# A change to a kernel

A Trainium2 kernel in Tile for eight cores. Each change is traced through the code before it is run; then its result is given, and at the end why.

## The inputs

From the reference program:

~~~python
kernel_name = 'mk_adj_ffn_d1_adj_r2_6ab273'
~~~

The reference program's inputs, by name, type and shape, before any split over the cores:

~~~text
x: bfloat16 [1354, 256]
adj: bfloat16 [1354, 1354]
L0_gnn_Wq: bfloat16 [256, 256]
L0_gnn_bq: bfloat16 [256]
L0_gnn_Wk: bfloat16 [256, 256]
L0_gnn_bk: bfloat16 [256]
L0_gnn_Wv: bfloat16 [256, 256]
L0_gnn_bv: bfloat16 [256]
L0_ffn_router_w: bfloat16 [256, 8]
L0_ffn_w1: bfloat16 [8, 256, 1024]
L0_ffn_b1: bfloat16 [8, 1024]
L0_ffn_w2: bfloat16 [8, 1024, 256]
L0_ffn_b2: bfloat16 [8, 256]
L0_ffn_gamma: bfloat16 [8, 256]
L0_ffn_beta: bfloat16 [8, 256]
~~~

## The kernel

This version passes the check below.

~~~python
import concourse.bass as bass
from concourse import mybir
from concourse.replica_groups import get_cc_xor_peer_info
AF = mybir.ActivationFunctionType
OP = mybir.AluOpType
AX = mybir.AxisListType
BF = mybir.dt.bfloat16
F32 = mybir.dt.float32
U32 = mybir.dt.uint32
ET = mybir.EngineType
N, D, F, E = 1354, 256, 1024, 8
NT = 11
TC = 170
HB = 85
C = 64
def input_shard_spec():
    return {}
def kernel(tc, ins, outs):
    nc = tc.nc
    with tc.sbuf_pool(name="sb", bufs=1) as sb, tc.psum_pool(name="ps", bufs=1) as ps:
        with tc.manual_schedule(engines={ET.PE, ET.DVE, ET.Activation, ET.Pool, ET.SP}):
            res, every = body(tc, nc, ins, sb, ps)
        gather(tc, nc, res, every, outs[0])
def gather(tc, nc, res, every, out):
    for h in range(2):
        nc.sync.dma_start(out=out[h * HB:(h + 1) * HB, :], in_=res[h][:])
    dup = 8 * TC - N
    with tc.collective(replica_groups=[list(range(8))], shared_outs=[t[:] for t in every], sems=2) as cc:
        for arm in tc.SwitchCoreId([ET.Pool], n=256):
            rank = arm.logical % 8
            if rank:
                to = get_cc_xor_peer_info(arm.logical, rank, node_id_4=arm.node_id_4)
                for h in range(2):
                    cc.remote_dma(every[h][:, rank - 1, :], res[h][:], remote_sem=cc.sems[h],
                                  pid=to.peer_pid, routing_id=to.peer_routing_id, dma_engine_mask=to.peer_dma_mask)
            else:
                inc = sum(get_cc_xor_peer_info(arm.logical + r, r, node_id_4=arm.node_id_4).peer_dma_mask.bit_count()
                          for r in range(1, 8))
                cc.wait_entry_barrier(synchronizes=[])
                for h in range(2):
                    cc.wait_inc(cc.sems[h], inc, acquire=[every[h][:]])
    rows = out[TC:7 * TC, :].rearrange("(r h p) d -> h p r d", h=2, p=HB)
    nc.sync.dma_start(out=rows[0], in_=every[0][:, :6, :])
    nc.scalar.dma_start(out=out[7 * TC:N - HB, :], in_=every[0][dup:, 6, :])
    nc.sync.dma_start(out=rows[1], in_=every[1][:, :6, :])
    nc.scalar.dma_start(out=out[N - HB:, :], in_=every[1][:, 6, :])
def body(tc, nc, ins, sb, ps):
    V, S, G, T = nc.vector, nc.scalar, nc.gpsimd, nc.tensor
    def st(shape, dt=F32, name=None, bufs=1):
        return sb.tile(shape, dt, name=name, tag=name, bufs=bufs)
    nbuf = {"A": 2, "B": 4, "C": 1, "D": 1}
    def pt(tag, dt=F32):
        w = 512 if dt == F32 else 1024
        return ps.tile([128, w], dt, name="ps_" + tag + ("f" if dt == F32 else "h"), tag=tag, bufs=nbuf[tag])
    x_sb = st([128, NT, D], BF, "x_sb")
    adj = st([HB, 2, NT * 128], BF, "adj")
    xo = st([HB, 2, D], BF, "xo")
    wq = st([128, 2, D], BF, "wq")
    wk = st([128, 2, D], BF, "wk")
    wv = st([128, 2, D], BF, "wv")
    ones = st([128, 512], BF, "ones")
    V.memset(ones[:], 1.0)
    V.memset(x_sb[64:128, NT - 1, :], 0.0)
    idf = st([128, 128], F32, "idf")
    G.memset(idf[:], 0.0)
    G.affine_select(out=idf[:], in_=idf[:], compare_op=OP.not_equal, fill=1.0, base=0,
                    pattern=[[-1, 128]], channel_multiplier=1)
    G.memset(adj[:, :, N:], -1e30)
    def ldx(a, b):
        nc.sync.dma_start(out=x_sb[:, a:b, :], in_=ins["x"][a * 128:b * 128, :].rearrange("(t p) d -> p t d", p=128))
    ldx(0, 2)
    ldx(2, 5)
    ldx(5, 8)
    S.preload_act_table_set("natural_log_exp_and_others")
    S.dma_start(out=x_sb[:, 8:10, :], in_=ins["x"][1024:1280, :].rearrange("(t p) d -> p t d", p=128))
    S.dma_start(out=x_sb[:N - 1280, 10, :], in_=ins["x"][1280:N, :])
    pid = nc.sync.partition_id()
    start = nc.s_assert_within(pid * TC - (pid // 7) * (8 * TC - N), 0, N - TC,
                                skip_runtime_bounds_check_because="pid is in range(8)")
    nc.sync.dma_start(out=xo[:], in_=ins["x"][bass.ds(start, TC), :].rearrange("(h p) d -> p h d", p=HB))
    nc.sync.dma_start(out=wk[:], in_=ins["L0_gnn_Wk"].rearrange("(t p) d -> p t d", p=128))
    nc.sync.dma_start(out=wq[:], in_=ins["L0_gnn_Wq"].rearrange("(t p) d -> p t d", p=128))
    nc.sync.dma_start(out=adj[:, :, :N], in_=ins["adj"][bass.ds(start, TC), :].rearrange("(h p) j -> p h j", p=HB))
    rw = st([128, 2, E], BF, "rw")
    S.dma_start(out=rw[:], in_=ins["L0_ffn_router_w"].rearrange("(t p) e -> p t e", p=128))
    rows = st([64, 128], BF, "rows")
    S.dma_start(out=rows[:], in_=ins["L0_ffn_b1"].rearrange("e (t p) -> (e t) p", p=128))
    S.dma_start(out=wv[:], in_=ins["L0_gnn_Wv"].rearrange("(t p) d -> p t d", p=128))
    w1, w2 = [], []
    for e in range(E):
        w1.append(st([128, 2, F], BF, f"w1_{e}"))
        w2.append(st([128, 8, D], BF, f"w2_{e}"))
        nc.sync.dma_start(out=w1[e][:], in_=ins["L0_ffn_w1"][e].rearrange("(t p) f -> p t f", p=128))
        nc.sync.dma_start(out=w2[e][:], in_=ins["L0_ffn_w2"][e].rearrange("(t p) d -> p t d", p=128))
    epa = st([128, 1], F32, "epa")
    V.memset(epa[:], 1e-5)
    epb = st([128, 1], F32, "epb")
    V.memset(epb[:], 1e-6)
    onf = st([128, 128], F32, "onf")
    G.memset(onf[:], 1.0)
    idb = st([128, 128], BF, "idb")
    V.tensor_copy(out=idb[:], in_=idf[:])
    id2 = st([HB, HB], BF, "id2")
    V.tensor_scalar(out=id2[:], in0=idf[:HB, :HB], scalar1=2.0, scalar2=None, op0=OP.mult)
    nid = st([HB, HB], F32, "nid")
    V.tensor_scalar(out=nid[:], in0=idf[:HB, :HB], scalar1=-1.0, scalar2=None, op0=OP.mult)
    bqc = st([128, 2], BF, "bqc")
    G.dma_start(out=bqc[:], in_=ins["L0_gnn_bq"].rearrange("(t p) -> p t", p=128))
    bvc = st([128, 2], BF, "bvc")
    G.dma_start(out=bvc[:], in_=ins["L0_gnn_bv"].rearrange("(t p) -> p t", p=128))
    bv = st([1, D], BF, "bv")
    G.dma_start(out=bv[:], in_=ins["L0_gnn_bv"].rearrange("(o d) -> o d", o=1))
    acc = pt("D")
    wb = [acc]
    def W(n, cols=512):
        for _ in range(n):
            T.matmul(out=wb[0][:, :cols], lhsT=ones[:, :128], rhs=ones[:, :cols], start=True, stop=True,
                     skip_group_check=True)
    def rstd(o, var, eps):
        S.activation(out=o, in_=var, func=AF.Ln, bias=eps)
        S.activation(out=o, in_=o, func=AF.Exp, scale=-0.5)
    class LN:
        def __init__(self, src, n, parts, name):
            self.src, self.n, self.parts = src, n, parts
            self.bs = st([parts, n, 6], F32, name + "_bs")
            self.mv = st([parts, n, 2], F32, name + "_mv")
            self.rs = st([parts, n], F32, name + "_rs")
            self.nm = st([parts, n], F32, name + "_nm")
        def stat(self, *idx):
            for i in idx:
                V.bn_stats(out=self.bs[:, i, :], in_=self.src[:, i, :])
        def aggr(self):
            for i in range(self.n):
                V.bn_aggr(out=self.mv[:, i, :], in_=self.bs[:, i, :])
        def stats(self):
            self.stat(*range(self.n))
            self.aggr()
        def rstd(self):
            rstd(self.rs[:], self.mv[:, :, 1], epa[:self.parts, :])
        def nmr(self):
            G.tensor_tensor(out=self.nm[:], in0=self.mv[:, :, 0], in1=self.rs[:], op=OP.mult)
            G.tensor_scalar(out=self.nm[:], in0=self.nm[:], scalar1=-1.0, scalar2=None, op0=OP.mult)
        def norm(self, eng, out, i):
            if eng == "A":
                S.activation(out=out, in_=self.src[:, i, :], func=AF.Identity, bias=self.nm[:, i:i + 1],
                             scale=self.rs[:, i:i + 1])
            else:
                (V if eng == "V" else G).tensor_scalar(out=out, in0=self.src[:, i, :], scalar1=self.mv[:, i, 0:1],
                                                       scalar2=self.rs[:, i:i + 1], op0=OP.subtract, op1=OP.mult)
    xn = st([128, NT, D], BF, "xn")
    xnT = st([128, 2, NT * 128], BF, "xnT")
    lg0 = LN(x_sb[:, 0:5, :], 5, 128, "ln0")
    lg1 = LN(x_sb[:, 5:8, :], 3, 128, "ln1")
    lg2 = LN(x_sb[:, 8:11, :], 3, 128, "ln2")
    lgo = LN(xo, 2, HB, "lno")
    xno = st([HB, 2, D], BF, "xno")
    xnoT = st([128, 2, TC], BF, "xnoT")
    def norm(lg, a, i, eng):
        lg.norm(eng, xn[:, a + i, :], i)
    def tr(a, n):
        p = pt("A", BF)
        for i in range(n):
            for dt in range(2):
                T.transpose(out=p[:, dt * 512 + i * 128:dt * 512 + (i + 1) * 128],
                            in_=xn[:, a + i, dt * 128:(dt + 1) * 128], identity=idb[:])
        return p
    def ev(p, a, n, eng):
        o = xnT[:, :, a * 128:(a + n) * 128]
        i = p[:].rearrange("p (t j) -> p t j", t=2)[:, :, :n * 128]
        V.tensor_copy(out=o, in_=i) if eng == "V" else S.copy(out=o, in_=i)
    W(8)
    lg0.stats()
    lg1.stat(0)
    lgo.stats()
    lg0.rstd()
    lg0.nmr()
    norm(lg0, 0, 3, "G")
    W(4)
    gm = st([128, 2, D], BF, "gm")
    pg = pt("C")
    for dt in range(2):
        for ot in range(2):
            T.matmul(out=pg[:, dt * D:(dt + 1) * D], lhsT=wq[:, ot, dt * 128:(dt + 1) * 128], rhs=wk[:, ot, :],
                     start=(ot == 0), stop=(ot == 1))
    pc = pt("B")
    for dt in range(2):
        T.matmul(out=pc[:, 0:E], lhsT=ones[:, :128], rhs=rw[:, dt, :], start=(dt == 0), stop=(dt == 1))
    T.matmul(out=pc[:, 64:128], lhsT=rows[:], rhs=idb[:64, :64], start=True, stop=True)
    for dt in range(2):
        for ot in range(2):
            T.matmul(out=pc[:, 16 + dt:17 + dt], lhsT=wk[:, ot, dt * 128:(dt + 1) * 128],
                     rhs=bqc[:, ot:ot + 1], start=(ot == 0), stop=(ot == 1))
    W(2)
    lg1.stat(1, 2)
    lg1.aggr()
    norm(lg0, 0, 1, "A")
    lgo.rstd()
    S.mul(out=gm[:], in_=pg[:].rearrange("p (t d) -> p t d", t=2), mul=1.0 / 16)
    for h in range(2):
        lgo.norm("V", xno[:, h, :], h)
    norm(lg0, 0, 0, "V")
    norm(lg0, 0, 2, "V")
    lg1.rstd()
    lg1.nmr()
    norm(lg1, 5, 0, "G")
    norm(lg0, 0, 4, "A")
    p = pt("C", BF)
    for h in range(2):
        for dt in range(2):
            T.transpose(out=p[:, dt * 256 + h * 86:dt * 256 + h * 86 + HB],
                        in_=xno[:, h, dt * 128:(dt + 1) * 128], identity=idb[:HB, :HB])
    for h in range(2):
        V.tensor_copy(out=xnoT[:, :, h * HB:(h + 1) * HB],
                      in_=p[:, :512].rearrange("p (t i) -> p t i", t=2)[:, :, h * 86:h * 86 + HB])
    p0 = tr(0, 2)
    ev(p0, 0, 2, "A")
    p1 = tr(2, 2)
    ev(p1, 2, 2, "A")
    W(1, 256)
    lg2.stat(0)
    rwc = st([128, 2, E], F32, "rwc")
    rwp = st([128, 2, 2, E], BF, "rwp")
    kb = st([128, 2], F32, "kb")
    V.tensor_scalar(out=kb[:], in0=pc[:, 16:18], scalar1=1.0 / 16, scalar2=None, op0=OP.mult)
    for dt in range(2):
        V.scalar_tensor_tensor(out=rwc[:, dt, :], in0=pc[:, 0:E], scalar=-1.0 / D, in1=rw[:, dt, :],
                               op0=OP.mult, op1=OP.add)
    bcol = st([128, 64], F32, "bcol")
    S.copy(out=bcol[:], in_=pc[:, 64:128])
    tT = st([128, 2, TC], BF, "tT")
    ptt = [pt("C"), pt("B")]
    for dt2 in range(2):
        for dt in range(2):
            T.matmul(out=ptt[dt2][:, :TC], lhsT=gm[:, dt, dt2 * 128:(dt2 + 1) * 128],
                     rhs=xnoT[:, dt, :], start=(dt == 0), stop=(dt == 1))
    V.tensor_scalar(out=tT[:, 0, :], in0=ptt[0][:, :TC], scalar1=kb[:, 0:1], scalar2=None, op0=OP.add)
    S.activation(out=tT[:, 1, :], in_=ptt[1][:, :TC], func=AF.Identity, bias=kb[:, 1:2])
    norm(lg1, 5, 1, "V")
    norm(lg1, 5, 2, "A")
    lg2.stat(1, 2)
    lg2.aggr()
    lg2.rstd()
    lg2.nmr()
    groups = [(0, 3), (3, 6), (6, 9), (9, 11)]
    sc = []
    mx4 = st([128, 4, TC], F32, "mx4")
    def sadj(b):
        t0, t1 = groups[b]
        p = pt("B")
        sc.append(p)
        for t in range(t0, t1):
            o = (t - t0) * TC
            for h in range(2):
                T.matmul(out=p[:, o + h * HB:o + (h + 1) * HB], lhsT=adj[:, h, t * 128:(t + 1) * 128], rhs=id2[:],
                         start=(t == t0 and h == 0), stop=False)
    def scores(b):
        t0, t1 = groups[b]
        for t in range(t0, t1):
            o = (t - t0) * TC
            for dt in range(2):
                T.matmul(out=sc[b][:, o:o + TC], lhsT=xnT[:, dt, t * 128:(t + 1) * 128], rhs=tT[:, dt, :],
                         start=False, stop=(t == t1 - 1 and dt == 1))
    def smax(b):
        t0, t1 = groups[b]
        V.tensor_reduce(out=mx4[:, b, :], in_=sc[b][:, :(t1 - t0) * TC].rearrange("p (t i) -> p i t", i=TC),
                        axis=AX.X, op=OP.max)
    def mmax(b, eng):
        eng.tensor_tensor(out=mx4[:, 0, :], in0=mx4[:, 0, :], in1=mx4[:, b, :], op=OP.max)
    for b in range(3):
        sadj(b)
    scores(0)
    p2 = tr(4, 2)
    ev(p2, 4, 2, "V")
    p3 = tr(6, 2)
    ev(p3, 6, 2, "A")
    smax(0)
    norm(lg2, 8, 2, "G")
    norm(lg2, 8, 0, "V")
    norm(lg2, 8, 1, "A")
    sadj(3)
    W(1)
    scores(1)
    p4 = tr(8, 2)
    ev(p4, 8, 2, "A")
    smax(1)
    mmax(1, V)
    p5 = tr(10, 1)
    ev(p5, 10, 1, "A")
    W(1)
    scores(2)
    smax(2)
    mmax(2, V)
    scores(3)
    smax(3)
    mmax(3, V)
    G.tensor_copy(out=rwp[:, :, 0, :], in_=rwc[:])
    G.tensor_tensor(out=rwp[:, :, 1, :], in0=rwc[:], in1=rwp[:, :, 0, :], op=OP.subtract)
    b1r = st([128, E, 128], BF, "b1r")
    G.memset(b1r[:], 0.0)
    G.dma_start(out=b1r[0:4, :, :], in_=ins["L0_ffn_b1"][:, :F // 2].rearrange("e (t p) -> t e p", p=128))
    gam = st([E, D], BF, "gam")
    G.dma_start(out=gam[:], in_=ins["L0_ffn_gamma"][:, :])
    rows2 = st([16, 128], BF, "rows2")
    G.dma_start(out=rows2[:], in_=ins["L0_ffn_b2"].rearrange("e (t p) -> (e t) p", p=128))
    bet = st([E, D], BF, "bet")
    G.dma_start(out=bet[:], in_=ins["L0_ffn_beta"][:, :])
    eq = st([128, 4, 128], BF, "eq")
    G.affine_select(out=eq[:], in_=ones[:, :].rearrange("p (q r) -> p q r", q=4), compare_op=OP.is_ge, fill=0.0,
                    base=0, pattern=[[128, 4], [1, 128]], channel_multiplier=-C)
    G.affine_select(out=eq[:], in_=eq[:], compare_op=OP.is_ge, fill=0.0, base=C - 1,
                    pattern=[[-128, 4], [-1, 128]], channel_multiplier=C)
    tri = st([HB, HB], BF, "tri")
    G.affine_select(out=tri[:], in_=ones[:HB, :HB], compare_op=OP.is_ge, fill=0.0, base=0,
                    pattern=[[1, HB]], channel_multiplier=-1)
    ioe = st([HB, E], F32, "ioe")
    G.iota(ioe[:], pattern=[[1, E]], base=0, channel_multiplier=0, allow_small_or_imprecise_dtypes=True)
    iot = st([HB, C, E], BF, "iot")
    G.iota(iot[:], pattern=[[1, C], [0, E]], base=1, channel_multiplier=0, allow_small_or_imprecise_dtypes=True)
    every = [st([HB, 7, D], BF, f"every{h}") for h in range(2)]
    for t in every:
        G.memset(t[:], 0.0)
    pw = pt("A", BF)
    for dt in range(2):
        for ot in range(2):
            T.transpose(out=pw[:, dt * D + ot * 128:dt * D + (ot + 1) * 128],
                        in_=wv[:, ot, dt * 128:(dt + 1) * 128], identity=idb[:])
    for dt in range(2):
        for h in range(2):
            T.transpose(out=pw[:, 512 + dt * 256 + h * 86:512 + dt * 256 + h * 86 + HB],
                        in_=xo[:, h, dt * 128:(dt + 1) * 128], identity=idb[:HB, :HB])
    xoT = st([128, 2, 172], BF, "xoT")
    S.copy(out=xoT[:], in_=pw[:, 512:].rearrange("p (t i) -> p t i", t=2)[:, :, :172])
    wvT = st([128, 2, D], BF, "wvT")
    S.copy(out=wvT[:], in_=pw[:, :2 * D].rearrange("p (t d) -> p t d", t=2))
    cx = pt("C")
    for h in range(2):
        for dt in range(2):
            for k in range(2):
                first = h == 0 and dt == 0 and k == 0
                n = 128 if first else HB
                T.matmul(out=cx[:n, 256 + h * E:256 + (h + 1) * E], lhsT=bvc[:, dt:dt + 1].to_broadcast([128, n]),
                         rhs=rwp[:, dt, k, :], start=first, stop=False, skip_group_check=True)
                T.matmul(out=cx[:HB, 256 + h * E:256 + (h + 1) * E], lhsT=xoT[:, dt, h * 86:h * 86 + HB],
                         rhs=rwp[:, dt, k, :], start=False, stop=False, skip_group_check=True)
    W(2)
    pm_ = pt("A")
    for h in range(2):
        T.transpose(out=pm_[:HB, h * 128:(h + 1) * 128], in_=mx4[:, 0, h * HB:(h + 1) * HB], identity=idf[:])
    mx = st([HB, 2], F32, "mx")
    V.tensor_reduce(out=mx[:], in_=pm_[:HB, :256].rearrange("p (h j) -> p h j", h=2), axis=AX.X, op=OP.max)
    nmd = st([HB, 2, HB], BF, "nmd")
    V.tensor_tensor(out=nmd[:], in0=nid[:].unsqueeze(1).to_broadcast([HB, 2, HB]),
                    in1=mx[:].unsqueeze(2).to_broadcast([HB, 2, HB]), op=OP.mult)
    pv = pt("A")
    for dt in range(2):
        for ot in range(2):
            for k in range(2):
                T.matmul(out=pv[:, dt * E:(dt + 1) * E], lhsT=wv[:, ot, dt * 128:(dt + 1) * 128],
                         rhs=rwp[:, ot, k, :], start=(ot == 0 and k == 0), stop=(ot == 1 and k == 1),
                         skip_group_check=True)
    W(3)
    wvr = st([128, 2, 2, E], BF, "wvr")
    wvp = pv[:, :2 * E].rearrange("p (t e) -> p t e", t=2)
    V.tensor_copy(out=wvr[:, :, 0, :], in_=wvp)
    V.tensor_tensor(out=wvr[:, :, 1, :], in0=wvp, in1=wvr[:, :, 0, :], op=OP.subtract)
    P = st([128, NT, TC], BF, "P")
    for b, (t0, t1) in enumerate(groups):
        n = t1 - t0
        T.matmul(out=sc[b][:, :n * TC], lhsT=ones[:HB, :128],
                 rhs=nmd[:].rearrange("p h i -> p (h i)").unsqueeze(1).to_broadcast([HB, n, TC]),
                 start=False, stop=True, skip_group_check=True)
        S.activation(out=P[:, t0:t1, :], in_=sc[b][:, :n * TC].rearrange("p (t i) -> p t i", i=TC), func=AF.Exp)
    pu = [pt("A"), pt("A")]
    def uacc(b):
        for t in range(*groups[b]):
            for dt in range(2):
                T.matmul(out=pu[dt][:, :TC], lhsT=xn[:, t, dt * 128:(dt + 1) * 128], rhs=P[:, t, :],
                         start=(t == 0), stop=(t == NT - 1))
    sp = st([128, 3, TC], F32, "sp")
    for b in range(3):
        t0, t1 = groups[b]
        V.tensor_reduce(out=sp[:, b, :], in_=P[:, t0:t1, :].rearrange("p t i -> p i t"), axis=AX.X, op=OP.add)
        if b:
            V.tensor_tensor(out=sp[:, 0, :], in0=sp[:, 0, :], in1=sp[:, b, :], op=OP.add)
    uacc(0)
    uacc(1)
    uacc(2)
    for t in range(*groups[3]):
        T.matmul(out=cx[:, :TC], lhsT=ones[:, :128], rhs=P[:, t, :], start=False, stop=False, skip_group_check=True)
    T.matmul(out=cx[:, :TC], lhsT=onf[:], rhs=sp[:, 0, :], start=False, stop=True, skip_group_check=True)
    uacc(3)
    wb[0] = pt("B")
    for h in range(2):
        T.matmul(out=acc[:HB, h * D:(h + 1) * D], lhsT=ones[0:1, :HB], rhs=bv[:], start=(h == 0), stop=False,
                 skip_group_check=True)
        T.matmul(out=acc[:HB, h * D:(h + 1) * D], lhsT=idb[:HB, :HB], rhs=xo[:, h, :], start=False, stop=False,
                 skip_group_check=True)
    uT = st([128, 2, TC], BF, "uT")
    rsi = st([128, TC], F32, "rsi")
    S.activation(out=rsi[:], in_=cx[:, :TC], func=AF.Ln)
    S.activation(out=rsi[:], in_=rsi[:], func=AF.Exp, scale=-1.0)
    for dt in range(2):
        V.tensor_tensor(out=uT[:, dt, :], in0=pu[dt][:, :TC], in1=rsi[:], op=OP.mult)
    pl = cx[:, 256:256 + 2 * E]
    for h in range(2):
        for dt in range(2):
            for k in range(2):
                T.matmul(out=pl[:HB, h * E:(h + 1) * E], lhsT=uT[:, dt, h * HB:(h + 1) * HB],
                         rhs=wvr[:, dt, k, :], start=False, stop=(dt == 1 and k == 1 and h == 1), skip_group_check=True)
    for h in range(2):
        for dt in range(2):
            T.matmul(out=acc[:HB, h * D:(h + 1) * D], lhsT=uT[:, dt, h * HB:(h + 1) * HB], rhs=wvT[:, dt, :],
                     start=False, stop=(dt == 1), skip_group_check=True)
    x1 = acc[:HB, :].rearrange("p (h d) -> p h d", h=2)
    lx = LN(x1, 2, HB, "lx")
    v8 = st([HB, 2, 8], F32, "v8")
    i8 = st([HB, 2, 8], U32, "i8")
    for h in range(2):
        V.max(out=v8[:, h, :], in_=pl[:HB, h * E:(h + 1) * E])
    for h in range(2):
        V.max_index(out=i8[:, h, :], in_max=v8[:, h, :], in_values=pl[:HB, h * E:(h + 1) * E])
    mk = st([HB, 2, 2, E], BF, "mk")
    V.tensor_tensor(out=mk[:], in0=ioe[:].unsqueeze(1).unsqueeze(1).to_broadcast([HB, 2, 2, E]),
                    in1=i8[:, :, 0:2].rearrange("p h k -> p k h").unsqueeze(3).to_broadcast([HB, 2, 2, E]),
                    op=OP.is_equal)
    ms = st([HB, 2, E], BF, "ms")
    V.tensor_tensor(out=ms[:], in0=mk[:, 0], in1=mk[:, 1], op=OP.add)
    lx.stats()
    lx.rstd()
    W(1)
    pp = pt("A")
    T.matmul(out=pp[:HB, 0:E], lhsT=tri[:], rhs=ms[:, 0, :], start=True, stop=True)
    T.matmul(out=pp[:HB, E:2 * E], lhsT=tri[:], rhs=ms[:, 1, :], start=True, stop=False)
    T.matmul(out=pp[:HB, E:2 * E], lhsT=ones[:HB, :HB], rhs=ms[:, 0, :], start=False, stop=True)
    W(3)
    pm = st([HB, 2, E], BF, "pm")
    V.tensor_tensor(out=pm[:], in0=pp[:HB, :2 * E].rearrange("p (h e) -> p h e", h=2), in1=ms[:], op=OP.mult)
    sel = st([HB, 2, C, E], BF, "sel")
    def mksel(h):
        V.tensor_tensor(out=sel[:, h], in0=iot[:], in1=pm[:, h, :].unsqueeze(1).to_broadcast([HB, C, E]),
                        op=OP.is_equal)
    mksel(0)
    V.scalar_tensor_tensor(out=lx.nm[:], in0=lx.mv[:, :, 0], scalar=-1.0, in1=lx.rs[:], op0=OP.mult, op1=OP.mult)
    xf = st([HB, 2, D], BF, "xf")
    lx.norm("A", xf[:, 0, :], 0)
    mksel(1)
    lx.norm("A", xf[:, 1, :], 1)
    gamb = st([128, 4, D], BF, "gamb")
    for q2 in range(2):
        p = pt("B")
        for k in range(2):
            T.matmul(out=p[:, k * D:(k + 1) * D], lhsT=eq[:E, 2 * q2 + k, :], rhs=gam[:], start=True, stop=True)
        S.copy(out=gamb[:, 2 * q2:2 * q2 + 2, :], in_=p[:].rearrange("p (t d) -> p t d", t=2))
    W(4)
    p2c = pt("C")
    T.matmul(out=p2c[:, :16], lhsT=rows2[:], rhs=idb[:16, :16], start=True, stop=True)
    b2c = st([128, 16], F32, "b2c")
    S.copy(out=b2c[:], in_=p2c[:, :16])
    xs = st([128, 2, E, C], BF, "xs")
    for dt in range(2):
        p = pt("B")
        for h in range(2):
            T.matmul(out=p[:], lhsT=xf[:, h, dt * 128:(dt + 1) * 128], rhs=sel[:, h].rearrange("p c e -> p (c e)"),
                     start=(h == 0), stop=(h == 1))
        i = p[:].rearrange("p (c e) -> p e c", e=E)
        for e0 in (0, 4):
            if dt == 0:
                V.tensor_copy(out=xs[:, dt, e0:e0 + 4], in_=i[:, e0:e0 + 4])
            else:
                S.copy(out=xs[:, dt, e0:e0 + 4], in_=i[:, e0:e0 + 4])
    xsb = st([128, 2, E, C], BF, "xsb")
    for dt in range(2):
        G.tensor_tensor(out=xsb[:, dt], in0=xs[:, dt],
                        in1=b2c[:].rearrange("p (e t) -> p t e", t=2)[:, dt, :].unsqueeze(2).to_broadcast([128, E, C]),
                        op=OP.add)
    dl = st([HB, 2], F32, "dl")
    V.tensor_tensor(out=dl[:], in0=v8[:, :, 1], in1=v8[:, :, 0], op=OP.subtract)
    V.tensor_tensor(out=dl[:], in0=dl[:], in1=lx.rs[:], op=OP.mult)
    g2 = st([HB, 2, 2], F32, "g2")
    ex = st([HB, 2], F32, "ex")
    S.activation(out=ex[:], in_=dl[:], func=AF.Exp)
    V.tensor_scalar(out=dl[:], in0=ex[:], scalar1=1.0, scalar2=None, op0=OP.add)
    V.reciprocal(out=g2[:, 0, :], in_=dl[:])
    V.tensor_tensor(out=g2[:, 1, :], in0=ex[:], in1=g2[:, 0, :], op=OP.mult)
    wm = st([HB, 2, 2, E], F32, "wm")
    G.tensor_tensor(out=wm[:], in0=mk[:], in1=g2[:].unsqueeze(3).to_broadcast([HB, 2, 2, E]), op=OP.mult)
    wt = st([HB, 2, E], BF, "wt")
    G.tensor_tensor(out=wt[:], in0=wm[:, 0], in1=wm[:, 1], op=OP.add)
    ws = st([HB, 2, E, C], BF, "ws")
    for h in range(2):
        G.tensor_tensor(out=ws[:, h], in0=sel[:, h].rearrange("p c e -> p e c"),
                        in1=wt[:, h, :].unsqueeze(2).to_broadcast([HB, E, C]), op=OP.mult)
    hTs, pzs, zts = {}, {}, {}
    def Hst(e):
        hT = hTs[e] = st([128, 8, C], BF, "hT", bufs=3)
        pa, pb = pt("B"), pt("B")
        for ft in range(4, 8):
            for dt in range(2):
                T.matmul(out=pa[:, (ft - 4) * C:(ft - 3) * C], lhsT=w1[e][:, dt, ft * 128:(ft + 1) * 128],
                         rhs=xs[:, dt, e, :], start=(ft == 4 and dt == 0), stop=(ft == 7 and dt == 1))
        T.matmul(out=pb[:, :4 * C], lhsT=b1r[:, e, :], rhs=eq[:, 0:2, :].rearrange("p q r -> p (q r)"),
                 start=True, stop=False)
        for ft in range(4):
            for dt in range(2):
                T.matmul(out=pb[:, ft * C:(ft + 1) * C], lhsT=w1[e][:, dt, ft * 128:(ft + 1) * 128],
                         rhs=xs[:, dt, e, :], start=False, stop=(ft == 3 and dt == 1))
        for ft in range(4, 8):
            S.activation(out=hT[:, ft, :], in_=pa[:, (ft - 4) * C:(ft - 3) * C], func=AF.Relu,
                         bias=bcol[:, e * 8 + ft:e * 8 + ft + 1])
        V.tensor_scalar(out=hT[:, 0:4, :], in0=pb[:, :4 * C].rearrange("p (t c) -> p t c", c=C),
                        scalar1=0.0, scalar2=None, op0=OP.max)
    def Zst(e):
        q, e2 = divmod(e, 2)
        if e2 == 0:
            pzs[q] = pt("A")
        pz, hT = pzs[q], hTs[e]
        for ft in range(8):
            for dt in range(2):
                o = dt * 128 + e2 * C
                T.matmul(out=pz[:, o:o + C], lhsT=w2[e][:, ft, dt * 128:(dt + 1) * 128], rhs=hT[:, ft, :],
                         start=(e2 == 0 and ft == 0 and dt == 0), stop=(e2 == 1 and dt == 1 and ft == 7))
        if e2 == 1:
            zT = zts[q] = st([128, 2, 2, C], BF, "zT", bufs=2)
            V.tensor_tensor(out=zT[:], in0=pz[:, :256].rearrange("p (t e c) -> p t e c", t=2, e=2),
                            in1=xsb[:, :, e - 1:e + 1, :], op=OP.add)
    zgs = {}
    def Tst(q):
        z = pt("C" if q % 2 == 0 else "B")
        zT = zts[q]
        for dt in range(2):
            T.matmul(out=z[:, dt * 128:(dt + 1) * 128], lhsT=zT[:, dt].rearrange("p e c -> p (e c)"), rhs=idb[:],
                     start=True, stop=True)
        for h in range(2):
            T.matmul(out=z[:, 256 + h * HB:256 + (h + 1) * HB],
                     lhsT=ws[:, h, 2 * q:2 * q + 2, :].rearrange("p e c -> p (e c)"), rhs=idb[:HB, :HB],
                     start=True, stop=True)
        bs = st([128, 6], F32, "zbs", bufs=2)
        mv = st([128, 2], F32, "zmv", bufs=2)
        V.bn_stats(out=bs[:], in_=z[:, :D])
        V.bn_aggr(out=mv[:], in_=bs[:])
        zgs[q] = z, mv
    def Rst(q):
        z, mv = zgs[q]
        rs = st([128, 1], F32, "zrs", bufs=2)
        rstd(rs[:], mv[:, 1:2], epb[:])
        zg = st([128, D], BF, "zg", bufs=2)
        V.scalar_tensor_tensor(out=zg[:], in0=z[:, :D], scalar=mv[:, 0:1], in1=gamb[:, q, :],
                               op0=OP.subtract, op1=OP.mult)
        wsT = st([128, TC], BF, "wsT", bufs=2)
        S.activation(out=wsT[:], in_=z[:, 256:256 + TC], func=AF.Copy, scale=rs[:])
        zgs[q] = zg, wsT
    def ACC(q):
        zg, wsT = zgs[q]
        for h in range(2):
            T.matmul(out=acc[:HB, h * D:(h + 1) * D], lhsT=wsT[:, h * HB:(h + 1) * HB], rhs=zg[:],
                     start=False, stop=(q == 3), skip_group_check=True)
    W(1)
    Hst(0)
    Hst(1)
    Zst(0)
    p = pt("C")
    for h in range(2):
        T.matmul(out=p[:E, h * HB:(h + 1) * HB], lhsT=wt[:, h, :], rhs=idb[:HB, :HB], start=True, stop=True)
    wtT = st([E, TC], BF, "wtT")
    S.copy(out=wtT[:], in_=p[:E, :TC])
    Hst(2)
    Zst(1)
    for h in range(2):
        T.matmul(out=acc[:HB, h * D:(h + 1) * D], lhsT=wtT[:, h * HB:(h + 1) * HB], rhs=bet[:],
                 start=False, stop=False, skip_group_check=True)
    Hst(3)
    Zst(2)
    Tst(0)
    Hst(4)
    Rst(0)
    Zst(3)
    Hst(5)
    Zst(4)
    ACC(0)
    Tst(1)
    Hst(6)
    Rst(1)
    Zst(5)
    Hst(7)
    Zst(6)
    ACC(1)
    Tst(2)
    Zst(7)
    Rst(2)
    Tst(3)
    Rst(3)
    ACC(2)
    ACC(3)
    res = [st([HB, D], BF, f"res{h}") for h in range(2)]
    V.tensor_copy(out=res[0][:], in_=acc[:HB, :D])
    S.copy(out=res[1][:], in_=acc[:HB, D:])
    return res, every
~~~

## The check

Each version is built for the chip and then run in the instruction-level simulator with its race detector on. The run must end, and the outputs must be finite and agree with the reference within bounds. A version can fail by a data race, a semaphore race, a deadlock, NaN or inf, wrong values, a read of memory that it has not written, or a refusal by the build. The simulator fills memory that was never written with NaN and refuses most reads of bytes that still belong to an earlier tile. Tile gives a tile its slot at its first write; tiles of one tag take their slots in the order in which the code first writes them, while other ready work may be reordered; a deadlock over slots is found when the kernel is built.

## Change 1, to the kernel above

~~~diff
--- before.py
+++ after.py
@@ -53,7 +53,7 @@
         w = 512 if dt == F32 else 1024
         return ps.tile([128, w], dt, name="ps_" + tag + ("f" if dt == F32 else "h"), tag=tag, bufs=nbuf[tag])
     x_sb = st([128, NT, D], BF, "x_sb")
-    adj = st([HB, 2, NT * 128], BF, "adj")
+    adj = st([HB, 2, N], BF, "adj")
     xo = st([HB, 2, D], BF, "xo")
     wq = st([128, 2, D], BF, "wq")
     wk = st([128, 2, D], BF, "wk")
@@ -65,12 +65,12 @@
     G.memset(idf[:], 0.0)
     G.affine_select(out=idf[:], in_=idf[:], compare_op=OP.not_equal, fill=1.0, base=0,
                     pattern=[[-1, 128]], channel_multiplier=1)
-    G.memset(adj[:, :, N:], -1e30)
     def ldx(a, b):
         nc.sync.dma_start(out=x_sb[:, a:b, :], in_=ins["x"][a * 128:b * 128, :].rearrange("(t p) d -> p t d", p=128))
     ldx(0, 2)
     ldx(2, 5)
     ldx(5, 8)
+    S.dma_start(out=wk[:], in_=ins["L0_gnn_Wk"].rearrange("(t p) d -> p t d", p=128))
     S.preload_act_table_set("natural_log_exp_and_others")
     S.dma_start(out=x_sb[:, 8:10, :], in_=ins["x"][1024:1280, :].rearrange("(t p) d -> p t d", p=128))
     S.dma_start(out=x_sb[:N - 1280, 10, :], in_=ins["x"][1280:N, :])
@@ -78,9 +78,8 @@
     start = nc.s_assert_within(pid * TC - (pid // 7) * (8 * TC - N), 0, N - TC,
                                 skip_runtime_bounds_check_because="pid is in range(8)")
     nc.sync.dma_start(out=xo[:], in_=ins["x"][bass.ds(start, TC), :].rearrange("(h p) d -> p h d", p=HB))
-    nc.sync.dma_start(out=wk[:], in_=ins["L0_gnn_Wk"].rearrange("(t p) d -> p t d", p=128))
     nc.sync.dma_start(out=wq[:], in_=ins["L0_gnn_Wq"].rearrange("(t p) d -> p t d", p=128))
-    nc.sync.dma_start(out=adj[:, :, :N], in_=ins["adj"][bass.ds(start, TC), :].rearrange("(h p) j -> p h j", p=HB))
+    nc.sync.dma_start(out=adj[:], in_=ins["adj"][bass.ds(start, TC), :].rearrange("(h p) j -> p h j", p=HB))
     rw = st([128, 2, E], BF, "rw")
     S.dma_start(out=rw[:], in_=ins["L0_ffn_router_w"].rearrange("(t p) e -> p t e", p=128))
     rows = st([64, 128], BF, "rows")
@@ -102,16 +101,13 @@
     V.tensor_copy(out=idb[:], in_=idf[:])
     id2 = st([HB, HB], BF, "id2")
     V.tensor_scalar(out=id2[:], in0=idf[:HB, :HB], scalar1=2.0, scalar2=None, op0=OP.mult)
-    nid = st([HB, HB], F32, "nid")
-    V.tensor_scalar(out=nid[:], in0=idf[:HB, :HB], scalar1=-1.0, scalar2=None, op0=OP.mult)
     bqc = st([128, 2], BF, "bqc")
     G.dma_start(out=bqc[:], in_=ins["L0_gnn_bq"].rearrange("(t p) -> p t", p=128))
     bvc = st([128, 2], BF, "bvc")
     G.dma_start(out=bvc[:], in_=ins["L0_gnn_bv"].rearrange("(t p) -> p t", p=128))
     bv = st([1, D], BF, "bv")
     G.dma_start(out=bv[:], in_=ins["L0_gnn_bv"].rearrange("(o d) -> o d", o=1))
-    acc = pt("D")
-    wb = [acc]
+    wb = [pt("D")]
     def W(n, cols=512):
         for _ in range(n):
             T.matmul(out=wb[0][:, :cols], lhsT=ones[:, :128], rhs=ones[:, :cols], start=True, stop=True,
@@ -147,40 +143,59 @@
             else:
                 (V if eng == "V" else G).tensor_scalar(out=out, in0=self.src[:, i, :], scalar1=self.mv[:, i, 0:1],
                                                        scalar2=self.rs[:, i:i + 1], op0=OP.subtract, op1=OP.mult)
-    xn = st([128, NT, D], BF, "xn")
-    xnT = st([128, 2, NT * 128], BF, "xnT")
-    lg0 = LN(x_sb[:, 0:5, :], 5, 128, "ln0")
-    lg1 = LN(x_sb[:, 5:8, :], 3, 128, "ln1")
-    lg2 = LN(x_sb[:, 8:11, :], 3, 128, "ln2")
+    xnT = st([128, 2, N], BF, "xnT")
+    lgs = [LN(x_sb[:, 0:4, :], 4, 128, "ln0"), LN(x_sb[:, 4:8, :], 4, 128, "ln1"), LN(x_sb[:, 8:11, :], 3, 128, "ln2")]
+    lg0, lg1, lg2 = lgs
     lgo = LN(xo, 2, HB, "lno")
     xno = st([HB, 2, D], BF, "xno")
     xnoT = st([128, 2, TC], BF, "xnoT")
-    def norm(lg, a, i, eng):
-        lg.norm(eng, xn[:, a + i, :], i)
+    dg = [st([128, 128], BF, f"dg{t}") for t in range(NT)]
+    def rsj(t):
+        return lgs[t // 4].rs[:, t % 4:t % 4 + 1]
+    def diag(t, eng):
+        if eng == "A":
+            S.activation(out=dg[t][:], in_=idb[:], func=AF.Copy, scale=rsj(t))
+        else:
+            (V if eng == "V" else G).tensor_scalar(out=dg[t][:], in0=idb[:], scalar1=rsj(t), scalar2=None, op0=OP.mult)
+    def rows_of(t):
+        return min(128, N - t * 128)
     def tr(a, n):
-        p = pt("A", BF)
+        p = pt("A")
         for i in range(n):
+            m = rows_of(a + i)
             for dt in range(2):
-                T.transpose(out=p[:, dt * 512 + i * 128:dt * 512 + (i + 1) * 128],
-                            in_=xn[:, a + i, dt * 128:(dt + 1) * 128], identity=idb[:])
+                T.matmul(out=p[:, dt * 256 + i * 128:dt * 256 + i * 128 + m],
+                         lhsT=x_sb[:m, a + i, dt * 128:(dt + 1) * 128], rhs=dg[a + i][:m, :m], start=True, stop=True)
         return p
     def ev(p, a, n, eng):
-        o = xnT[:, :, a * 128:(a + n) * 128]
-        i = p[:].rearrange("p (t j) -> p t j", t=2)[:, :, :n * 128]
+        m = min((a + n) * 128, N) - a * 128
+        o = xnT[:, :, a * 128:a * 128 + m]
+        i = p[:].rearrange("p (t j) -> p t j", t=2)[:, :, :m]
         V.tensor_copy(out=o, in_=i) if eng == "V" else S.copy(out=o, in_=i)
+    def center(w, name, eng):
+        wc = st([128, 2, D], BF, name)
+        sm = st([128, 2], F32, name + "_s")
+        jk = st([128, 2, D], BF, name + "_j")
+        for t in range(2):
+            S.activation(out=jk[:, t, :], in_=w[:, t, :], func=AF.Copy, accum_out=sm[:, t:t + 1])
+        G.tensor_scalar(out=sm[:], in0=sm[:], scalar1=-1.0 / D, scalar2=None, op0=OP.mult)
+        for t in range(2):
+            if eng[t] == "A":
+                S.activation(out=wc[:, t, :], in_=w[:, t, :], func=AF.Identity, bias=sm[:, t:t + 1])
+            else:
+                G.tensor_scalar(out=wc[:, t, :], in0=w[:, t, :], scalar1=sm[:, t:t + 1], scalar2=None, op0=OP.add)
+        return wc
     W(8)
+    wkc = center(wk, "wkc", "AA")
     lg0.stats()
-    lg1.stat(0)
+    lg0.rstd()
     lgo.stats()
-    lg0.rstd()
-    lg0.nmr()
-    norm(lg0, 0, 3, "G")
     W(4)
     gm = st([128, 2, D], BF, "gm")
     pg = pt("C")
     for dt in range(2):
         for ot in range(2):
-            T.matmul(out=pg[:, dt * D:(dt + 1) * D], lhsT=wq[:, ot, dt * 128:(dt + 1) * 128], rhs=wk[:, ot, :],
+            T.matmul(out=pg[:, dt * D:(dt + 1) * D], lhsT=wq[:, ot, dt * 128:(dt + 1) * 128], rhs=wkc[:, ot, :],
                      start=(ot == 0), stop=(ot == 1))
     pc = pt("B")
     for dt in range(2):
@@ -188,36 +203,32 @@
     T.matmul(out=pc[:, 64:128], lhsT=rows[:], rhs=idb[:64, :64], start=True, stop=True)
     for dt in range(2):
         for ot in range(2):
-            T.matmul(out=pc[:, 16 + dt:17 + dt], lhsT=wk[:, ot, dt * 128:(dt + 1) * 128],
+            T.matmul(out=pc[:, 16 + dt:17 + dt], lhsT=wkc[:, ot, dt * 128:(dt + 1) * 128],
                      rhs=bqc[:, ot:ot + 1], start=(ot == 0), stop=(ot == 1))
-    W(2)
-    lg1.stat(1, 2)
+    lgo.rstd()
+    diag(0, "V")
+    diag(1, "V")
+    diag(2, "A")
+    diag(3, "A")
+    lg1.stat(0)
+    for h in range(2):
+        lgo.norm("V", xno[:, h, :], h)
+    lg1.stat(1, 2, 3)
     lg1.aggr()
-    norm(lg0, 0, 1, "A")
-    lgo.rstd()
+    p0 = tr(0, 2)
     S.mul(out=gm[:], in_=pg[:].rearrange("p (t d) -> p t d", t=2), mul=1.0 / 16)
-    for h in range(2):
-        lgo.norm("V", xno[:, h, :], h)
-    norm(lg0, 0, 0, "V")
-    norm(lg0, 0, 2, "V")
-    lg1.rstd()
-    lg1.nmr()
-    norm(lg1, 5, 0, "G")
-    norm(lg0, 0, 4, "A")
+    ev(p0, 0, 2, "A")
+    p1 = tr(2, 2)
     p = pt("C", BF)
     for h in range(2):
         for dt in range(2):
             T.transpose(out=p[:, dt * 256 + h * 86:dt * 256 + h * 86 + HB],
                         in_=xno[:, h, dt * 128:(dt + 1) * 128], identity=idb[:HB, :HB])
+    ev(p1, 2, 2, "A")
     for h in range(2):
         V.tensor_copy(out=xnoT[:, :, h * HB:(h + 1) * HB],
                       in_=p[:, :512].rearrange("p (t i) -> p t i", t=2)[:, :, h * 86:h * 86 + HB])
-    p0 = tr(0, 2)
-    ev(p0, 0, 2, "A")
-    p1 = tr(2, 2)
-    ev(p1, 2, 2, "A")
-    W(1, 256)
-    lg2.stat(0)
+    lg1.rstd()
     rwc = st([128, 2, E], F32, "rwc")
     rwp = st([128, 2, 2, E], BF, "rwp")
     kb = st([128, 2], F32, "kb")
@@ -227,72 +238,69 @@
                                op0=OP.mult, op1=OP.add)
     bcol = st([128, 64], F32, "bcol")
     S.copy(out=bcol[:], in_=pc[:, 64:128])
+    lg2.stats()
+    for t in (4, 5):
+        diag(t, "A")
+    groups = [(0, 512), (512, 1024), (1024, N)]
+    sc = {}
+    mxs = st([HB, 2, 3], F32, "mxs")
+    nmx = st([HB, 2], F32, "nmx")
+    def sadj(h, b, tag="B"):
+        j0, j1 = groups[b]
+        p = sc[h, b] = pt(tag)
+        T.matmul(out=p[:HB, :j1 - j0], lhsT=id2[:], rhs=adj[:, h, j0:j1], start=True, stop=False)
+    def scores(h, b):
+        j0, j1 = groups[b]
+        for dt in range(2):
+            T.matmul(out=sc[h, b][:HB, :j1 - j0], lhsT=tT[:, dt, h * HB:(h + 1) * HB], rhs=xnT[:, dt, j0:j1],
+                     start=False, stop=(dt == 1))
+    def smax(h, b):
+        j0, j1 = groups[b]
+        V.tensor_reduce(out=mxs[:, h, b:b + 1], in_=sc[h, b][:HB, :j1 - j0], axis=AX.X, op=OP.max)
+    def neg(h):
+        V.tensor_reduce(out=nmx[:, h:h + 1], in_=mxs[:, h, :], axis=AX.X, op=OP.max, negate=True)
+    sadj(0, 0)
     tT = st([128, 2, TC], BF, "tT")
     ptt = [pt("C"), pt("B")]
+    sadj(1, 0)
     for dt2 in range(2):
         for dt in range(2):
             T.matmul(out=ptt[dt2][:, :TC], lhsT=gm[:, dt, dt2 * 128:(dt2 + 1) * 128],
                      rhs=xnoT[:, dt, :], start=(dt == 0), stop=(dt == 1))
+    S.activation(out=tT[:, 1, :], in_=ptt[1][:, :TC], func=AF.Identity, bias=kb[:, 1:2])
     V.tensor_scalar(out=tT[:, 0, :], in0=ptt[0][:, :TC], scalar1=kb[:, 0:1], scalar2=None, op0=OP.add)
-    S.activation(out=tT[:, 1, :], in_=ptt[1][:, :TC], func=AF.Identity, bias=kb[:, 1:2])
-    norm(lg1, 5, 1, "V")
-    norm(lg1, 5, 2, "A")
-    lg2.stat(1, 2)
-    lg2.aggr()
     lg2.rstd()
-    lg2.nmr()
-    groups = [(0, 3), (3, 6), (6, 9), (9, 11)]
-    sc = []
-    mx4 = st([128, 4, TC], F32, "mx4")
-    def sadj(b):
-        t0, t1 = groups[b]
-        p = pt("B")
-        sc.append(p)
-        for t in range(t0, t1):
-            o = (t - t0) * TC
-            for h in range(2):
-                T.matmul(out=p[:, o + h * HB:o + (h + 1) * HB], lhsT=adj[:, h, t * 128:(t + 1) * 128], rhs=id2[:],
-                         start=(t == t0 and h == 0), stop=False)
-    def scores(b):
-        t0, t1 = groups[b]
-        for t in range(t0, t1):
-            o = (t - t0) * TC
-            for dt in range(2):
-                T.matmul(out=sc[b][:, o:o + TC], lhsT=xnT[:, dt, t * 128:(t + 1) * 128], rhs=tT[:, dt, :],
-                         start=False, stop=(t == t1 - 1 and dt == 1))
-    def smax(b):
-        t0, t1 = groups[b]
-        V.tensor_reduce(out=mx4[:, b, :], in_=sc[b][:, :(t1 - t0) * TC].rearrange("p (t i) -> p i t", i=TC),
-                        axis=AX.X, op=OP.max)
-    def mmax(b, eng):
-        eng.tensor_tensor(out=mx4[:, 0, :], in0=mx4[:, 0, :], in1=mx4[:, b, :], op=OP.max)
-    for b in range(3):
-        sadj(b)
-    scores(0)
+    diag(6, "V")
+    diag(7, "V")
     p2 = tr(4, 2)
-    ev(p2, 4, 2, "V")
+    ev(p2, 4, 2, "A")
+    scores(0, 0)
+    scores(1, 0)
     p3 = tr(6, 2)
+    sadj(0, 1)
+    sadj(1, 1)
     ev(p3, 6, 2, "A")
-    smax(0)
-    norm(lg2, 8, 2, "G")
-    norm(lg2, 8, 0, "V")
-    norm(lg2, 8, 1, "A")
-    sadj(3)
-    W(1)
-    scores(1)
+    for t in (8, 9, 10):
+        diag(t, "V")
+    smax(0, 0)
+    smax(1, 0)
     p4 = tr(8, 2)
     ev(p4, 8, 2, "A")
-    smax(1)
-    mmax(1, V)
+    scores(0, 1)
+    scores(1, 1)
     p5 = tr(10, 1)
     ev(p5, 10, 1, "A")
-    W(1)
-    scores(2)
-    smax(2)
-    mmax(2, V)
-    scores(3)
-    smax(3)
-    mmax(3, V)
+    smax(0, 1)
+    smax(1, 1)
+    sadj(0, 2, "D")
+    sadj(1, 2, "C")
+    scores(0, 2)
+    scores(1, 2)
+    smax(0, 2)
+    neg(0)
+    smax(1, 2)
+    neg(1)
+    wvc = center(wv, "wvc", "AA")
     G.tensor_copy(out=rwp[:, :, 0, :], in_=rwc[:])
     G.tensor_tensor(out=rwp[:, :, 1, :], in0=rwc[:], in1=rwp[:, :, 0, :], op=OP.subtract)
     b1r = st([128, E, 128], BF, "b1r")
@@ -321,96 +329,104 @@
         G.memset(t[:], 0.0)
     pw = pt("A", BF)
     for dt in range(2):
-        for ot in range(2):
-            T.transpose(out=pw[:, dt * D + ot * 128:dt * D + (ot + 1) * 128],
-                        in_=wv[:, ot, dt * 128:(dt + 1) * 128], identity=idb[:])
-    for dt in range(2):
         for h in range(2):
             T.transpose(out=pw[:, 512 + dt * 256 + h * 86:512 + dt * 256 + h * 86 + HB],
                         in_=xo[:, h, dt * 128:(dt + 1) * 128], identity=idb[:HB, :HB])
+    for dt in range(2):
+        for ot in range(2):
+            T.transpose(out=pw[:, dt * D + ot * 128:dt * D + (ot + 1) * 128],
+                        in_=wvc[:, ot, dt * 128:(dt + 1) * 128], identity=idb[:])
+    pv = pt("A")
+    for dt in range(2):
+        for ot in range(2):
+            for k in range(2):
+                T.matmul(out=pv[:, dt * E:(dt + 1) * E], lhsT=wvc[:, ot, dt * 128:(dt + 1) * 128],
+                         rhs=rwp[:, ot, k, :], start=(ot == 0 and k == 0), stop=(ot == 1 and k == 1),
+                         skip_group_check=True)
     xoT = st([128, 2, 172], BF, "xoT")
     S.copy(out=xoT[:], in_=pw[:, 512:].rearrange("p (t i) -> p t i", t=2)[:, :, :172])
     wvT = st([128, 2, D], BF, "wvT")
     S.copy(out=wvT[:], in_=pw[:, :2 * D].rearrange("p (t d) -> p t d", t=2))
-    cx = pt("C")
     for h in range(2):
         for dt in range(2):
             for k in range(2):
-                first = h == 0 and dt == 0 and k == 0
-                n = 128 if first else HB
-                T.matmul(out=cx[:n, 256 + h * E:256 + (h + 1) * E], lhsT=bvc[:, dt:dt + 1].to_broadcast([128, n]),
-                         rhs=rwp[:, dt, k, :], start=first, stop=False, skip_group_check=True)
-                T.matmul(out=cx[:HB, 256 + h * E:256 + (h + 1) * E], lhsT=xoT[:, dt, h * 86:h * 86 + HB],
-                         rhs=rwp[:, dt, k, :], start=False, stop=False, skip_group_check=True)
-    W(2)
-    pm_ = pt("A")
-    for h in range(2):
-        T.transpose(out=pm_[:HB, h * 128:(h + 1) * 128], in_=mx4[:, 0, h * HB:(h + 1) * HB], identity=idf[:])
-    mx = st([HB, 2], F32, "mx")
-    V.tensor_reduce(out=mx[:], in_=pm_[:HB, :256].rearrange("p (h j) -> p h j", h=2), axis=AX.X, op=OP.max)
-    nmd = st([HB, 2, HB], BF, "nmd")
-    V.tensor_tensor(out=nmd[:], in0=nid[:].unsqueeze(1).to_broadcast([HB, 2, HB]),
-                    in1=mx[:].unsqueeze(2).to_broadcast([HB, 2, HB]), op=OP.mult)
-    pv = pt("A")
-    for dt in range(2):
-        for ot in range(2):
-            for k in range(2):
-                T.matmul(out=pv[:, dt * E:(dt + 1) * E], lhsT=wv[:, ot, dt * 128:(dt + 1) * 128],
-                         rhs=rwp[:, ot, k, :], start=(ot == 0 and k == 0), stop=(ot == 1 and k == 1),
-                         skip_group_check=True)
-    W(3)
+                o = pv[:HB, 256 + h * E:256 + (h + 1) * E]
+                T.matmul(out=o, lhsT=bvc[:, dt:dt + 1].to_broadcast([128, HB]), rhs=rwp[:, dt, k, :],
+                         start=(dt == 0 and k == 0), stop=False, skip_group_check=True)
+                T.matmul(out=o, lhsT=xoT[:, dt, h * 86:h * 86 + HB], rhs=rwp[:, dt, k, :],
+                         start=False, stop=(dt == 1 and k == 1), skip_group_check=True)
+    pvs = st([128, 2, 2 * E], F32, "pvs")
+    S.copy(out=pvs[:, 0, :], in_=pv[:, 0:2 * E])
+    S.copy(out=pvs[:HB, 1, :], in_=pv[:HB, 256:256 + 2 * E])
     wvr = st([128, 2, 2, E], BF, "wvr")
-    wvp = pv[:, :2 * E].rearrange("p (t e) -> p t e", t=2)
-    V.tensor_copy(out=wvr[:, :, 0, :], in_=wvp)
-    V.tensor_tensor(out=wvr[:, :, 1, :], in0=wvp, in1=wvr[:, :, 0, :], op=OP.subtract)
-    P = st([128, NT, TC], BF, "P")
-    for b, (t0, t1) in enumerate(groups):
-        n = t1 - t0
-        T.matmul(out=sc[b][:, :n * TC], lhsT=ones[:HB, :128],
-                 rhs=nmd[:].rearrange("p h i -> p (h i)").unsqueeze(1).to_broadcast([HB, n, TC]),
-                 start=False, stop=True, skip_group_check=True)
-        S.activation(out=P[:, t0:t1, :], in_=sc[b][:, :n * TC].rearrange("p (t i) -> p t i", i=TC), func=AF.Exp)
-    pu = [pt("A"), pt("A")]
-    def uacc(b):
-        for t in range(*groups[b]):
+    wvp = pvs[:, 0, :].rearrange("p (t e) -> p t e", t=2)
+    G.tensor_copy(out=wvr[:, :, 0, :], in_=wvp)
+    G.tensor_tensor(out=wvr[:, :, 1, :], in0=wvp, in1=wvr[:, :, 0, :], op=OP.subtract)
+    P = st([HB, 2, N], BF, "P")
+    PT = st([128, NT, TC], BF, "PT")
+    rsum = st([HB, 2, 3], F32, "rsum")
+    for h, b in ((0, 0), (0, 1), (1, 0), (1, 1), (0, 2), (1, 2)):
+        j0, j1 = groups[b]
+        S.activation(out=P[:, h, j0:j1], in_=sc[h, b][:HB, :j1 - j0], func=AF.Exp, bias=nmx[:, h:h + 1],
+                     accum_out=rsum[:, h, b:b + 1])
+    pu = []
+    prev = None
+    def uacc(ts):
+        for t in ts:
+            m = rows_of(t)
             for dt in range(2):
-                T.matmul(out=pu[dt][:, :TC], lhsT=xn[:, t, dt * 128:(dt + 1) * 128], rhs=P[:, t, :],
+                T.matmul(out=pu[dt][:, :TC], lhsT=x_sb[:m, t, dt * 128:(dt + 1) * 128], rhs=PT[:m, t, :],
                          start=(t == 0), stop=(t == NT - 1))
-    sp = st([128, 3, TC], F32, "sp")
-    for b in range(3):
-        t0, t1 = groups[b]
-        V.tensor_reduce(out=sp[:, b, :], in_=P[:, t0:t1, :].rearrange("p t i -> p i t"), axis=AX.X, op=OP.add)
-        if b:
-            V.tensor_tensor(out=sp[:, 0, :], in0=sp[:, 0, :], in1=sp[:, b, :], op=OP.add)
-    uacc(0)
-    uacc(1)
-    uacc(2)
-    for t in range(*groups[3]):
-        T.matmul(out=cx[:, :TC], lhsT=ones[:, :128], rhs=P[:, t, :], start=False, stop=False, skip_group_check=True)
-    T.matmul(out=cx[:, :TC], lhsT=onf[:], rhs=sp[:, 0, :], start=False, stop=True, skip_group_check=True)
-    uacc(3)
-    wb[0] = pt("B")
+    for ts in ((0, 1), (2, 3), (4, 5), (6, 7), (8, 9), (10,)):
+        p = pt("A", BF)
+        for h in range(2):
+            for i, t in enumerate(ts):
+                m = rows_of(t)
+                T.transpose(out=p[:m, i * 256 + h * 86:i * 256 + h * 86 + HB], in_=P[:, h, t * 128:t * 128 + m],
+                            identity=idb[:HB, :HB])
+        for i, t in enumerate(ts):
+            m = rows_of(t)
+            V.tensor_scalar(out=PT[:m, t, :].rearrange("p (h i) -> p h i", h=2),
+                            in0=p[:m, i * 256:i * 256 + 172].rearrange("p (h i) -> p h i", h=2)[:, :, :HB],
+                            scalar1=rsj(t)[:m], scalar2=None, op0=OP.mult)
+        if prev is None:
+            pu += [pt("B"), pt("B")]
+        else:
+            uacc(prev)
+        prev = ts
+    acc = pt("D")
     for h in range(2):
         T.matmul(out=acc[:HB, h * D:(h + 1) * D], lhsT=ones[0:1, :HB], rhs=bv[:], start=(h == 0), stop=False,
                  skip_group_check=True)
         T.matmul(out=acc[:HB, h * D:(h + 1) * D], lhsT=idb[:HB, :HB], rhs=xo[:, h, :], start=False, stop=False,
                  skip_group_check=True)
+    uacc(prev)
+    wb[0] = pt("A")
+    rsi = st([HB, 2], F32, "rsi")
+    V.tensor_reduce(out=rsi[:], in_=rsum[:], axis=AX.X, op=OP.add)
+    V.reciprocal(out=rsi[:], in_=rsi[:])
     uT = st([128, 2, TC], BF, "uT")
-    rsi = st([128, TC], F32, "rsi")
-    S.activation(out=rsi[:], in_=cx[:, :TC], func=AF.Ln)
-    S.activation(out=rsi[:], in_=rsi[:], func=AF.Exp, scale=-1.0)
-    for dt in range(2):
-        V.tensor_tensor(out=uT[:, dt, :], in0=pu[dt][:, :TC], in1=rsi[:], op=OP.mult)
-    pl = cx[:, 256:256 + 2 * E]
+    V.tensor_copy(out=uT[:, 0, :], in_=pu[0][:, :TC])
+    S.copy(out=uT[:, 1, :], in_=pu[1][:, :TC])
+    pla, px = pt("B"), pt("B")
     for h in range(2):
         for dt in range(2):
             for k in range(2):
-                T.matmul(out=pl[:HB, h * E:(h + 1) * E], lhsT=uT[:, dt, h * HB:(h + 1) * HB],
-                         rhs=wvr[:, dt, k, :], start=False, stop=(dt == 1 and k == 1 and h == 1), skip_group_check=True)
+                T.matmul(out=pla[:HB, h * E:(h + 1) * E], lhsT=uT[:, dt, h * HB:(h + 1) * HB],
+                         rhs=wvr[:, dt, k, :], start=(dt == 0 and k == 0), stop=(dt == 1 and k == 1),
+                         skip_group_check=True)
     for h in range(2):
         for dt in range(2):
-            T.matmul(out=acc[:HB, h * D:(h + 1) * D], lhsT=uT[:, dt, h * HB:(h + 1) * HB], rhs=wvT[:, dt, :],
-                     start=False, stop=(dt == 1), skip_group_check=True)
+            T.matmul(out=px[:HB, h * D:(h + 1) * D], lhsT=uT[:, dt, h * HB:(h + 1) * HB], rhs=wvT[:, dt, :],
+                     start=(dt == 0), stop=(dt == 1))
+    at = st([HB, 2, D], BF, "at")
+    pl = st([HB, 2 * E], F32, "pl")
+    for h in range(2):
+        V.scalar_tensor_tensor(out=pl[:, h * E:(h + 1) * E], in0=pla[:HB, h * E:(h + 1) * E], scalar=rsi[:, h:h + 1],
+                               in1=pvs[:HB, 1, h * E:(h + 1) * E], op0=OP.mult, op1=OP.add)
+        S.activation(out=at[:, h, :], in_=px[:HB, h * D:(h + 1) * D], func=AF.Copy, scale=rsi[:, h:h + 1])
+        T.matmul(out=acc[:HB, h * D:(h + 1) * D], lhsT=idb[:HB, :HB], rhs=at[:, h, :],
+                 start=False, stop=(h == 1), skip_group_check=True)
     x1 = acc[:HB, :].rearrange("p (h d) -> p h d", h=2)
     lx = LN(x1, 2, HB, "lx")
     v8 = st([HB, 2, 8], F32, "v8")
~~~

### Trace

1. Hunks, in order.
   - `adj` shrinks to `[HB, 2, N]`. Its pad memset goes, and its DMA writes `adj[:]`.
   - The `wk` load moves to the ACT queue.
   - `nid` goes. `acc = pt("D")` becomes `wb = [pt("D")]`.
   - `xn` goes. `xnT` becomes N wide, the LN groups become 4/4/3, and `dg[t]`, `diag`, `rows_of`, `center` appear. `tr` becomes matmuls into an F32 "A" tile.
   - `wkc` replaces `wk` in `pg` and `pc`.
   - Scores turn round: `sc[h, b]` holds 85 rows by up to 512 columns, in four "B" banks, "D" and "C". `mxs`, `nmx` are new.
   - `wvc` replaces `wv`, and the router bias moves from `cx` into `pv`.
   - `P` becomes `[HB, 2, N]`; `PT`, `rsum`, `pvs`, `pla`, `px`, `at` and an SBUF `pl` are new. `acc` takes "D" late, and `wb[0]` becomes an "A" tile.

2. Is the algebra kept without mean subtraction? `gm` is `wq^T wkc`, contracted over the out rows, and `tT` is indexed by the input column d. The key side is `rs_j * x_j`. Subtracting the mean of each `wk` row over d gives `sum t_d (x_d - mean)`, which is the old product. `center` sums over the free axis with `accum_out=sm[:, t:t + 1]`, multiplies by -1/D, and adds it as a bias. `kb` is made from `wkc` as well, so the bias part is centred too. For values, `wvT` and `pv` both use `wvc`, so the mean left in `u` is cancelled. The math holds.

3. `tr`/`ev` trips. `tr(0,2)`: m=128, columns `dt*256 + i*128`, last 384:512, so the bank is exactly filled. `ev` views 2 x 256 and takes 256. Middle, `tr(6,2)`: `rsj(6)` is `lgs[1].rs[:, 2:3]`. Last, `tr(10,1)`: m = 1354-1280 = 74, operands `x_sb[:74]` and `dg[10][:74,:74]`, output columns 0:74 and 256:330; `ev` takes m=74 into `xnT[:, :, 1280:1354]`. Every column read was written. Each matmul has `start=True`, which by the Trainium skill's PSUM page clears bits and not data over the bank; no column here is accumulated, so nothing is lost.

4. Who writes `rs` before `diag`? `lg0.rstd()` precedes diag 0 to 3. `lg1.rstd()` follows `lg1.aggr()` and precedes diag 4 to 7; `lg2.rstd()` precedes diag 8 to 10. `lg2.stats()` includes `aggr`. `lg1` gets stat 0 and then 1, 2, 3, so all four. Closed.

5. Is the "B" tag deadlocked? First writes run: `pc`, `sc[0,0]`, `sc[1,0]` (its matmul stands before the `ptt` matmuls), `ptt[1]`. The fifth, `sc[0,1]`, needs a slot: `pc` was last read by `kb`, `rwc` and `bcol`, all earlier. The sixth, `sc[1,1]`, needs another while `sc[0,0]` and `sc[1,0]` live until the exponentials. `ptt[1]` is read last by the `tT[:, 1, :]` activation, which waits only on earlier PE work, so that slot frees. A strict rotation would have picked `sc[0,0]`'s slot and hung, but slots come from a free pool. Four scores then live in "B".

6. "D" and "C" for the third group: the D warm-up tile's last writes are `W(8)` and `W(4)`; the other W calls before `wb[0] = pt("A")` are deleted. C passes `pg`, `p`, `ptt[0]`, then `sc[1,2]`; `ptt[0]` is read by V for `tT[:, 0, :]` before. `acc` waits for the exp of `sc[0,2]`. That exp needs `neg(0)`, which needs only `scores(0,2)`. No cycle.

7. "A" afterwards: `pw`, `pv`, six `p` tiles, then the W tile and `pp`. `pw` and `pv` are drained by ACT copies standing before the exponentials. The W tile lives until the last `W(1)` before `Hst(0)`; `pp` frees after `pm`, so `pzs[0]` gets that slot and `pzs[1]` the other. `pu` takes two "B" slots from scores already exponentiated, `pla` and `px` the remaining two. Closes.

8. Score shapes: `sadj(0,2)` is `id2` [85,85] by `adj[:, 0, 1024:1354]`, 330 columns with `start=True`; `scores` adds two with `start=False`. Group 0 needs xnT tiles 0 to 3, group 1 tiles 4 to 7, group 2 tiles 8 to 10; each `ev` precedes its `scores`. `mxs` gets all three columns before `neg`.

9. `P` to `PT`. First trip (0,1): both halves, columns `i*256 + h*86` up to 427; `in0` takes 172 and then keeps `:HB`, so the gap columns are not read. Last trip (10,): m=74, `PT[:74, 10, :]`, and `uacc` reads `PT[:m]` and `x_sb[:m]`. PT rows 74 to 127 of tile 10 are never read. `start=(t == 0)` and `stop=(t == NT - 1)` bracket all eleven t per `pu` bank.

10. `xoT` still copies 172 columns, with columns 85 and 171 not named by a transpose. Are they stale? The PSUM page says that a 2-byte transpose with an odd count zeroes the half-word after the last element. The starts 0 and 86 are even, so 85 and 171 are written.

11. PSUM flags. `pv`: the two `dt` groups finish before the columns at 256 start with `start=True`, and those two groups run one after the other. `pla` and `px` finish h=0 before h=1 starts. `acc`: one start at h=0; the h=1 columns find the bit clear and overwrite. `at` adds with `start=False`. No group is open across another's clear.

12. Operand legality. G now reads `wvp` from `pvs` in SBUF, so GPSIMD does not touch PSUM. `scalar_tensor_tensor` for `pl` has one PSUM tensor input. `pvs[:HB, 1, :]` is written by the second copy, and only those rows are read. All SBUF pairs start at partition 0. `accum_out` targets are F32. The Trainium skill does not say whether an accumulator output overwrites or adds; ACTIVATE's page describes the sum of the instruction's results, and both targets take it once per column.

13. Old names: `cx`, `mx4`, `nid`, `xn`, `norm(...)`, `sp` have no remaining use; `acc` is bound before `x1` and `ACC`. SBUF growth is about 2 to 3 KiB (P, PT, dg and the centre buffers against xn, mx4, sp and the old P), which is small.

14. Precision: `dg` rounds rs to bf16, a scale error of up to about 0.2% per key. `PT` rounds once more than the old P. `uT` is unnormalised but bf16 keeps relative error, and `wvr` keeps its hi/lo split. A top-2 flip is possible only at thin margins, and the `xo` part of the logits is treated as before.

15. Weighing: no fault is certain. The riskiest new access is the sixth "B" tile `sc[1,1]`, closed by the `tT[:, 1, :]` activation that releases `ptt[1]`. The remaining doubt is rounding at the router. The forecast is a pass.

Verdict before the run: it passes the check (chance of passing: 80 in 100).

### Result

The version passed the check.

## Why change 1 passed

A near version deadlocked:

~~~text
concourse.bass_interp.DeadlockException: Deadlock detected!
Tile ps_Cf_618 (needed by I-619, InstMatmult from kernel.py::472) is waiting for a slot of tag 'C' of pool 'ps' (bufs=1); all of that tag's slots are held by ps_Cf_539.
If the tiles on a line above must be live at the same time, raise bufs= for their tag or give some of them another tag.
Core 0, ins I-621, InstTensorCopy from kernel.py::474 deadlocked waiting for instruction I-619, InstMatmult from kernel.py::472 to complete in instruction I-621
Core 0, ins I-624, InstMatmult from kernel.py::479 deadlocked waiting for instruction I-619, InstMatmult from kernel.py::472 to start in instruction I-624
[cut]
~~~

From that version to this one:

~~~diff
--- before.py
+++ after.py
@@ -402,5 +402,5 @@
                  skip_group_check=True)
     uacc(prev)
-    wb[0] = pt("C")
+    wb[0] = pt("A")
     rsi = st([HB, 2], F32, "rsi")
     V.tensor_reduce(out=rsi[:], in_=rsum[:], axis=AX.X, op=OP.add)
~~~

The easiest break was the late warm-up tile, `wb[0] = pt("A")`. Its first write is the `W(1)` after `lx.rstd()`, and its last the `W(1)` just before `Hst(0)`. Until that last write it holds its slot.

Tag "C" has one buffer, and `p2c = pt("C")` is first written between those two writes. In the near version, `wb[0] = pt("C")` held that buffer. The `p2c` matmul waited for it, while the release waited for a `W(1)` placed later on TensorE. The message names I-619, a matmul, waiting for tag 'C' held by ps_Cf_539, then a copy (I-621) and a matmul (I-624) behind it. Counted from `wb[0] = pt("C")`, which is line 404 by the hunk header, lines 472, 474 and 479 are the `p2c` matmul, `S.copy(out=b2c[:], ...)` and the `xs` matmul. The warm-up tile is the last tile of tag "C" first written before `p2c`, so ps_Cf_539 is the warm-up tile.

With "A" (two buffers), the only other tile in that span is `pp`, which is free once `pm` has read it. `pzs[0]` is first written in `Zst(0)`, after the last `W(1)`. Tag "C" passes from `sc[1, 2]`, read by its exponential, to `p2c`.

The rule comes from the message and the stated check: a tile keeps its slot until its last access, and live tiles of a tag may not outnumber its buffers.

On a chip. No chip run of this version is shown, and a pass in the simulator leaves that open.

The trace in hindsight. Step 7 decided it: it followed the W tile to "the last `W(1)` before `Hst(0)`", counted `pp` beside it and placed `pzs[0]` and `pzs[1]`. Step 6 followed tag "C" only as far as `sc[1,2]` and left out `p2c`, so the hazard that the near version shows was not named; step 15 ranked `sc[1,1]` as riskiest instead.

Step 13 is false: "about 2 to 3 KiB". Per partition, 17364 bytes are added and 15932 removed, counting the new `P` and `rsi` against the old: 1432 bytes, about 1.4 KiB before padding.

Step 6 is false where it says that `neg(0)` "needs only `scores(0,2)`": it reads all of `mxs[:, 0, :]`, so it needs the scores of all three groups of half 0. The exponentials of (1, 0) and (1, 1) also stand before that of (0, 2) in the code, and they need `neg(1)`. All of that work stands before `acc`'s first write, so there is still no cycle.

Step 5 is false where it says that the `tT[:, 1, :]` activation "waits only on earlier PE work": its bias is `kb[:, 1:2]`, which VectorE writes from `pc`. That write stands earlier in the code, so the slot of `ptt[1]` still frees.

The pass settles step 14's rounding doubt for the test's inputs, step 12's accumulator question as the simulator models it, and step 5's free-pool reading.

To carry over. When a filler or warm-up PSUM tile moves to another tag, list every tile of that tag first written between the filler's first and last writes, and any first written earlier whose last access needs TensorE work placed after the filler's first write. Where TensorE's order is fixed, as by `manual_schedule` here, and TensorE makes those first writes, as it does for `p2c`, with one buffer there may be none, and with two no access to one of them may wait on the next one's first write or on TensorE work behind it.
